# Handshake semaphores of the general (per-tile) edge path: an initial credit from the vector engine and rebased wait values

A Trainium2 kernel in raw Bass, reviewed for correctness before it was run.

## The reference

~~~python
import numpy as np
import jax
import jax.numpy as jnp
def _softmax(x, axis=-1):
    return jax.nn.softmax(x, axis=axis)
def _gelu(x):
    return jax.nn.gelu(x, approximate=True)
def _silu(x):
    return jax.nn.silu(x)
def _sigmoid(x):
    return jax.nn.sigmoid(x)
def _layernorm(x, axis=-1, eps=1e-05):
    m = jnp.mean(x, axis=axis, keepdims=True)
    v = jnp.var(x, axis=axis, keepdims=True)
    return (x - m) / jnp.sqrt(v + eps)
def _scatter_add(tgt, idx, src, axis=0):
    return tgt.at[idx].add(src)
def _segment_sum(src, seg, n):
    return jax.ops.segment_sum(src, seg, n)
kernel_name = 'mk_gnn_resnorm_d2_gnn_r32_2594b8'
def setup_inputs(seed: int=0):
    np.random.seed(seed)
    _w = jnp.asarray
    def _rec_inputs():
        import jax
        import jax.numpy as jnp
        _gk = jax.random.key(seed)
        x = -0.0009044 + 1 * jax.random.normal(jax.random.fold_in(_gk, 1), (3125, 16), jnp.float32)
        _s = jax.random.randint(jax.random.fold_in(_gk, 2), (50000,), 0, 3125, jnp.int32)
        _d = jax.random.randint(jax.random.fold_in(_gk, 3), (50000,), 0, 3125, jnp.int32)
        _loop = jnp.arange(3125, dtype=jnp.int32)
        src = jnp.concatenate([_s, _d, _loop])
        dst = jnp.concatenate([_d, _s, _loop])
        _o = jnp.argsort(dst, stable=True)
        src = src[_o]
        dst = dst[_o]
        edge_attr_13 = 2.91757e-06 + 0.999892 * jax.random.normal(jax.random.fold_in(_gk, 12), (103125, 13), jnp.float32)
        return (x, src, dst, edge_attr_13)
    x, src, dst, edge_attr_13 = _rec_inputs()
    def _L0_gnn_setup():
        import jax, jax.numpy as jnp
        import numpy as np
        N_NODES = 3125
        N_EDGES = 100000
        FEAT = 16
        def gcn_conv(x, src, dst, W, b):
            n = x.shape[0]
            loop = jnp.arange(n, dtype=src.dtype)
            s = jnp.concatenate([src, loop])
            d = jnp.concatenate([dst, loop])
            deg = jax.ops.segment_sum(jnp.ones_like(d, dtype=x.dtype), d, num_segments=n)
            dinv = jnp.where(deg > 0, jax.lax.rsqrt(deg), 0.0)
            norm = dinv[s] * dinv[d]
            h = x @ W
            msg = h[s] * norm[:, None]
            out = jax.ops.segment_sum(msg, d, num_segments=n)
            return out + b
        key = jax.random.key(seed)
        k1, k2, k3, k4 = jax.random.split(key, 4)
        scale = 1.0 / np.sqrt(FEAT)
        return {'x': jax.random.normal(k1, (N_NODES, FEAT), dtype=jnp.float32), 'edge_index': jax.random.randint(k2, (2, N_EDGES), 0, N_NODES, dtype=jnp.int64) if jax.config.jax_enable_x64 else jax.random.randint(k2, (2, N_EDGES), 0, N_NODES, dtype=jnp.int32), 'W1': jax.random.normal(k3, (FEAT, 16), dtype=jnp.float32) * scale, 'b1': jnp.zeros((16,), dtype=jnp.float32), 'W2': jax.random.normal(k4, (16, FEAT), dtype=jnp.float32) * scale, 'b2': jnp.zeros((FEAT,), dtype=jnp.float32)}
    _L0_gnn_all = _L0_gnn_setup()
    _L0_gnn_in = {k: v for k, v in _L0_gnn_all.items() if k in ('W1', 'b1', 'W2', 'b2')}
    del _L0_gnn_all
    def _L1_gnn_setup():
        import jax, jax.numpy as jnp
        import numpy as np
        N = 50000
        E = 25000
        NC = 16
        FDIM = 13
        HID = 32
        NREPEATS = 2
        def _gru_cell(x, h, w_ih, w_hh, b_ih, b_hh):
            gi = x @ w_ih.T + b_ih
            gh = h @ w_hh.T + b_hh
            i_r, i_z, i_n = jnp.split(gi, 3, axis=1)
            h_r, h_z, h_n = jnp.split(gh, 3, axis=1)
            r = jax.nn.sigmoid(i_r + h_r)
            z = jax.nn.sigmoid(i_z + h_z)
            n = jnp.tanh(i_n + r * h_n)
            return (1.0 - z) * n + z * h
        key = jax.random.key(seed)
        ks = jax.random.split(key, 10)
        hx = jax.random.normal(ks[0], (N, NC), dtype=jnp.float32)
        edgefeats = jax.random.normal(ks[1], (E, FDIM), dtype=jnp.float32)
        edge_src = jax.random.randint(ks[2], (E,), 0, N, dtype=jnp.int32)
        edge_dst = jax.random.randint(ks[3], (E,), 0, N, dtype=jnp.int32)
        fnet_w1 = jax.random.normal(ks[4], (FDIM, HID), dtype=jnp.float32) * (1.0 / np.sqrt(FDIM))
        fnet_b1 = jnp.zeros((HID,), dtype=jnp.float32)
        fnet_w2 = jax.random.normal(ks[5], (HID, NC * NC), dtype=jnp.float32) * (0.1 / np.sqrt(HID))
        fnet_b2 = jnp.zeros((NC * NC,), dtype=jnp.float32)
        gru_w_ih = jax.random.normal(ks[6], (3 * NC, NC), dtype=jnp.float32) * (1.0 / np.sqrt(NC))
        gru_w_hh = jax.random.normal(ks[7], (3 * NC, NC), dtype=jnp.float32) * (1.0 / np.sqrt(NC))
        gru_b_ih = jnp.zeros((3 * NC,), dtype=jnp.float32)
        gru_b_hh = jnp.zeros((3 * NC,), dtype=jnp.float32)
        return {'hx': hx, 'edgefeats': edgefeats, 'edge_src': edge_src, 'edge_dst': edge_dst, 'fnet_w1': fnet_w1, 'fnet_b1': fnet_b1, 'fnet_w2': fnet_w2, 'fnet_b2': fnet_b2, 'gru_w_ih': gru_w_ih, 'gru_w_hh': gru_w_hh, 'gru_b_ih': gru_b_ih, 'gru_b_hh': gru_b_hh}
    _L1_gnn_all = _L1_gnn_setup()
    _L1_gnn_in = {k: v for k, v in _L1_gnn_all.items() if k in ('fnet_w1', 'fnet_b1', 'fnet_w2', 'fnet_b2', 'gru_w_ih', 'gru_w_hh', 'gru_b_ih', 'gru_b_hh')}
    del _L1_gnn_all
    return {'x': x, 'src': src, 'dst': dst, 'edge_attr_13': edge_attr_13, 'L0_gnn_W1': _L0_gnn_in['W1'], 'L0_gnn_b1': _L0_gnn_in['b1'], 'L0_gnn_W2': _L0_gnn_in['W2'], 'L0_gnn_b2': _L0_gnn_in['b2'], 'L1_gnn_fnet_w1': _L1_gnn_in['fnet_w1'], 'L1_gnn_fnet_b1': _L1_gnn_in['fnet_b1'], 'L1_gnn_fnet_w2': _L1_gnn_in['fnet_w2'], 'L1_gnn_fnet_b2': _L1_gnn_in['fnet_b2'], 'L1_gnn_gru_w_ih': _L1_gnn_in['gru_w_ih'], 'L1_gnn_gru_w_hh': _L1_gnn_in['gru_w_hh'], 'L1_gnn_gru_b_ih': _L1_gnn_in['gru_b_ih'], 'L1_gnn_gru_b_hh': _L1_gnn_in['gru_b_hh']}
def reference(x, src, dst, edge_attr_13, L0_gnn_W1, L0_gnn_b1, L0_gnn_W2, L0_gnn_b2, L1_gnn_fnet_w1, L1_gnn_fnet_b1, L1_gnn_fnet_w2, L1_gnn_fnet_b2, L1_gnn_gru_w_ih, L1_gnn_gru_w_hh, L1_gnn_gru_b_ih, L1_gnn_gru_b_hh):
    import jax
    import jax.numpy as jnp
    def _L0_gnn_ref(x, edge_index, W1, b1, W2, b2):
        import jax, jax.numpy as jnp
        import numpy as np
        N_NODES = 3125
        N_EDGES = 100000
        FEAT = 16
        def gcn_conv(x, src, dst, W, b):
            n = x.shape[0]
            loop = jnp.arange(n, dtype=src.dtype)
            s = jnp.concatenate([src, loop])
            d = jnp.concatenate([dst, loop])
            deg = jax.ops.segment_sum(jnp.ones_like(d, dtype=x.dtype), d, num_segments=n)
            dinv = jnp.where(deg > 0, jax.lax.rsqrt(deg), 0.0)
            norm = dinv[s] * dinv[d]
            h = x @ W
            msg = h[s] * norm[:, None]
            out = jax.ops.segment_sum(msg, d, num_segments=n)
            return out + b
        src, dst = (edge_index[0], edge_index[1])
        h = gcn_conv(x, src, dst, W1, b1)
        h = jax.nn.relu(h)
        out = gcn_conv(h, src, dst, W2, b2)
        return out
    def _L1_gnn_ref(hx, edgefeats, edge_src, edge_dst, fnet_w1, fnet_b1, fnet_w2, fnet_b2, gru_w_ih, gru_w_hh, gru_b_ih, gru_b_hh):
        import jax, jax.numpy as jnp
        import numpy as np
        N = 50000
        E = 25000
        NC = 16
        FDIM = 13
        HID = 32
        NREPEATS = 2
        def _gru_cell(x, h, w_ih, w_hh, b_ih, b_hh):
            gi = x @ w_ih.T + b_ih
            gh = h @ w_hh.T + b_hh
            i_r, i_z, i_n = jnp.split(gi, 3, axis=1)
            h_r, h_z, h_n = jnp.split(gh, 3, axis=1)
            r = jax.nn.sigmoid(i_r + h_r)
            z = jax.nn.sigmoid(i_z + h_z)
            n = jnp.tanh(i_n + r * h_n)
            return (1.0 - z) * n + z * h
        n_nodes, nc = hx.shape
        w = jax.nn.relu(edgefeats @ fnet_w1 + fnet_b1) @ fnet_w2 + fnet_b2
        W = w.reshape(-1, nc, nc)
        deg = jax.ops.segment_sum(jnp.ones((edge_dst.shape[0],), hx.dtype), edge_dst, num_segments=n_nodes)
        inv_deg = 1.0 / jnp.maximum(deg, 1.0)
        for _ in range(NREPEATS):
            xj = hx[edge_src]
            m = jnp.einsum('ei,eio->eo', xj, W)
            agg = jax.ops.segment_sum(m, edge_dst, num_segments=n_nodes)
            agg = agg * inv_deg[:, None]
            hx = _gru_cell(agg, hx, gru_w_ih, gru_w_hh, gru_b_ih, gru_b_hh)
        return hx
    edge_index = jnp.stack([src, dst])
    x = _layernorm(x + _L0_gnn_ref(x, edge_index, L0_gnn_W1, L0_gnn_b1, L0_gnn_W2, L0_gnn_b2), axis=-1)
    x = _layernorm(x + _L1_gnn_ref(x, edge_attr_13, src, dst, L1_gnn_fnet_w1, L1_gnn_fnet_b1, L1_gnn_fnet_w2, L1_gnn_fnet_b2, L1_gnn_gru_w_ih, L1_gnn_gru_w_hh, L1_gnn_gru_b_ih, L1_gnn_gru_b_hh), axis=-1)
    return x
_drawn_inputs = setup_inputs
def setup_inputs(seed=0):
    import zlib
    import numpy as np
    out = dict(_drawn_inputs(seed))
    spreads = {'L0_gnn_b1': (0.0, 0.1),
     'L0_gnn_b2': (0.0, 0.1),
     'L1_gnn_fnet_b1': (0.0, 0.8),
     'L1_gnn_fnet_b2': (0.0, 0.275),
     'L1_gnn_gru_b_ih': (0.0, 0.1),
     'L1_gnn_gru_b_hh': (0.0, 0.287)}
    factors = {'edge_attr_13': 3.961, 'L1_gnn_fnet_w1': 3.917, 'L1_gnn_fnet_w2': 2.815}
    for name, (base, spread) in spreads.items():
        noise = np.random.default_rng([zlib.crc32(name.encode()), seed]).standard_normal(out[name].shape)
        drawn = base * np.exp(spread * noise) if base else spread * noise
        out[name] = jnp.asarray(drawn.astype(out[name].dtype))
    for name, factor in factors.items():
        out[name] = (out[name] * factor).astype(out[name].dtype)
    return out
~~~

## The kernel before

This version passed the check below.

~~~python
import concourse.bass as bass
from concourse import mybir
from contextlib import ExitStack
NODES, FEAT, EDGES, EDGE_FEAT, HIDDEN = 3125, 16, 103125, 13, 32
P = 125
NT = NODES // P
TILES = EDGES // P
CH = 11
CHUNKS = TILES // CH
WIN = 8
SLOTS = CH * WIN
SPAN = 64
BLK = 456
BLOCKS = 7
ACCW = BLK * BLOCKS
GATES = 3 * FEAT
CW = CH * HIDDEN
XW = CH * WIN * FEAT
PAIRS = 35
DEG, GCN1, GCN2, GRU1, GRU2 = range(5)
def gnn_kernel(nc, x_in, src_in, dst_in, first_in, edge_t, w1_in, b1_in, gw1_in, gb1_in, gw2_in, gb2_in,
               w2_in, b2_in, wih_t, whh_t, bih_in, bhh_in, ident_in, iota_in, slot_in, out):
    f32, i32 = mybir.dt.float32, mybir.dt.int32
    ALU, ACT, AX = mybir.AluOpType, mybir.ActivationFunctionType, mybir.AxisListType
    ds = bass.ds
    ctx = ExitStack()
    with ctx:
        def sb(name, shape, dt=f32):
            return ctx.enter_context(nc.sbuf_tensor(name, shape, dt))
        def sem(name):
            return ctx.enter_context(nc.semaphore(name))
        src_i = sb("src_i", [P, TILES], i32)
        dst_i = sb("dst_i", [P, TILES], i32)
        dst_f = sb("dst_f", [P, TILES])
        onehot = sb("onehot", [P, TILES, WIN])
        hidden = sb("hidden", [P, TILES * HIDDEN])
        slot_node = sb("slot_node", [SLOTS, CHUNKS])
        first_i = sb("first_i", [CH, CHUNKS], i32)
        first_f = sb("first_f", [CH + 1, CHUNKS])
        ident = sb("ident", [P, P])
        iota = sb("iota", [P, BLK])
        slot_matrix = sb("slot_matrix", [CH + 1, SLOTS])
        ones = sb("ones", [P, P])
        w1b1 = sb("w1b1", [EDGE_FEAT + 1, HIDDEN])
        w2q = sb("w2q", [128, 4, FEAT])
        b2m = sb("b2m", [FEAT, FEAT])
        w2row = sb("w2row", [HIDDEN, FEAT * FEAT])
        b2row = sb("b2row", [1, FEAT * FEAT])
        gw = [sb("gw1", [FEAT, FEAT]), sb("gw2", [FEAT, FEAT])]
        gb = [sb("gb1", [P, FEAT]), sb("gb2", [P, FEAT])]
        wih = sb("wih", [FEAT, GATES])
        whh = sb("whh", [FEAT, GATES])
        bih = sb("bih", [P, GATES])
        bhh = sb("bhh", [P, GATES])
        idx = [sb(f"idx{s}", [P, CH], i32) for s in range(2)]
        xsrc = [sb(f"xsrc{s}", [P, CH, FEAT]) for s in range(2)]
        hidden_ring = [sb(f"hidden_ring{s}", [P, CW]) for s in range(2)]
        sums_sb = [sb(f"sums_sb{s}", [128, CW]) for s in range(2)]
        xsum_sb = [sb(f"xsum_sb{s}", [FEAT, SLOTS]) for s in range(2)]
        slots_sb = [sb(f"slots_sb{s}", [SLOTS, FEAT]) for s in range(2)]
        place = [sb(f"place{s}", [SLOTS, SPAN]) for s in range(2)]
        scratch = sb("scratch", [P, 3 * NT * GATES])
        edges_sb = [scratch[0:EDGE_FEAT + 1, s * CH * P:(s + 1) * CH * P] for s in range(2)]
        xwin = [scratch[:, s * XW:(s + 1) * XW] for s in range(2)]
        wide = scratch[:, 0:ACCW]
        gate_i, gate_h, gate_n = (scratch[:, k * NT * GATES:(k + 1) * NT * GATES]
                                  .rearrange("p (t g) -> p t g", g=GATES) for k in range(3))
        acc = sb("acc", [FEAT, ACCW])
        table_t = sb("table_t", [FEAT, NODES])
        x0 = sb("x0", [P, NT, FEAT])
        x1 = sb("x1", [P, NT, FEAT])
        table = sb("table", [P, NT, FEAT])
        y = sb("y", [P, NT, FEAT])
        z = sb("z", [P, NT, FEAT])
        dinv = sb("dinv", [P, NT, 1])
        inv_deg = sb("inv_deg", [P, NT, 1])
        stat = sb("stat", [P, NT, 1])
        var = sb("var", [P, NT, 1])
        worst = sb("worst", [P, 4])
        flag_f = sb("flag_f", [1, 1])
        flag_i = sb("flag_i", [1, 1], i32)
        g_idx = sb("g_idx", [P, 1], i32)
        g_x = sb("g_x", [P, FEAT])
        g_hidden = sb("g_hidden", [P, HIDDEN])
        g_hidden_t = sb("g_hidden_t", [HIDDEN, P])
        g_prod = sb("g_prod", [P, FEAT, FEAT])
        g_msg = sb("g_msg", [P, FEAT])
        bank = [ctx.enter_context(nc.psum_tensor(f"bank{i}", [128, 512], f32)) for i in range(8)]
        sum_bank, slot_bank, place_bank, mlp_bank = bank[0:2], bank[2:4], bank[4:6], bank[6:8]
        tables = [None] + [nc.dram_tensor(f"table_dram{k}", [NODES, FEAT], f32).ap() for k in range(1, 5)]
        ints_in = sem("ints_in")
        consts_in = sem("consts_in")
        edges_in = [sem(f"edges_in{s}") for s in range(2)]
        ones_set = sem("ones_set")
        dst_ready = sem("dst_ready")
        bases_ready = sem("bases_ready")
        flags_sum = sem("flags_sum")
        flag_ready = sem("flag_ready")
        v_step = sem("v_step")
        onehot_ready = sem("onehot_ready")
        acc_zero = sem("acc_zero")
        idx_ready = sem("idx_ready")
        gather_turn = sem("gather_turn")
        gathered = [None] + [[sem(f"gathered{k}_{s}") for s in range(2)] for k in range(1, 5)]
        xwin_ready = sem("xwin_ready")
        place_ready = sem("place_ready")
        summed = sem("summed")
        xsum_copied = sem("xsum_copied")
        slotted = sem("slotted")
        slots_copied = sem("slots_copied")
        placed = sem("placed")
        added = sem("added")
        mlp_done = sem("mlp_done")
        hidden_ready = sem("hidden_ready")
        hidden_copied = sem("hidden_copied")
        g_idx_ready = sem("g_idx_ready")
        g_gathered = [None] + [sem(f"g_gathered{k}") for k in range(1, 5)]
        g_hidden_copied = sem("g_hidden_copied")
        g_transposed = sem("g_transposed")
        g_hidden_ready = sem("g_hidden_ready")
        g_weights = sem("g_weights")
        g_prod_ready = sem("g_prod_ready")
        g_msg_ready = sem("g_msg_ready")
        g_wide_ready = sem("g_wide_ready")
        g_blocks = sem("g_blocks")
        g_added = sem("g_added")
        table_ready = sem("table_ready")
        table_stored = sem("table_stored")
        table_turned = sem("table_turned")
        table_t_ready = sem("table_t_ready")
        node_sums = sem("node_sums")
        node_hidden = sem("node_hidden")
        node_free = sem("node_free")
        rz_in = sem("rz_in")
        rz_out = sem("rz_out")
        n_in = sem("n_in")
        n_out = sem("n_out")
        sqrt_in = sem("sqrt_in")
        sqrt_out = sem("sqrt_out")
        out_ready = sem("out_ready")
        out_stored = sem("out_stored")
        N_CONSTS = 20
        ROOTS = (DEG, GCN2, GRU2)
        def steps(eng, step):
            for c in range(3):
                step(c, c % 2)
            with eng.Fori(0, PAIRS) as i:
                step(i * 2 + 3, 1)
                step(i * 2 + 4, 0)
            for c in (73, 74):
                step(c, c % 2)
        def acc_view(t):
            return acc[:, 0:NODES].rearrange("f (p t) -> f t p", t=NT)[:, t, :]
        block = ctx.enter_context(nc.Block())
        @block.sync
        def _(sp):
            sp.dma_start(dst_i[:, :], dst_in).then_inc(ints_in, 16)
            sp.dma_start(first_i[:, :], first_in).then_inc(ints_in, 16)
            sp.dma_start(src_i[:, :], src_in).then_inc(ints_in, 16)
            loads = [(ident[:, :], ident_in), (iota[:, :], iota_in), (slot_matrix[:, :], slot_in),
                     (x0[:, :, :], x_in.rearrange("(p t) f -> p t f", t=NT)),
                     (w1b1[0:EDGE_FEAT, :], w1_in), (w1b1[EDGE_FEAT:EDGE_FEAT + 1, :], b1_in),
                     (b2m[:, :], b2_in.rearrange("a (i o) -> (a i) o", o=FEAT)), (b2row[:, :], b2_in),
                     (w2row[:, :], w2_in), (gw[0][:, :], gw1_in), (gw[1][:, :], gw2_in),
                     (wih[:, :], wih_t), (whh[:, :], whh_t)]
            loads += [(w2q[q * HIDDEN:(q + 1) * HIDDEN, :, :],
                       w2_in[:, q * 64:(q + 1) * 64].rearrange("k (i o) -> k i o", o=FEAT)) for q in range(4)]
            loads += [(gb[0][:, :], gb1_in.to_broadcast([P, FEAT])), (gb[1][:, :], gb2_in.to_broadcast([P, FEAT])),
                      (bih[:, :], bih_in.to_broadcast([P, GATES])), (bhh[:, :], bhh_in.to_broadcast([P, GATES]))]
            assert len(loads) == N_CONSTS + 1
            for to, what in loads:
                sp.dma_start(to, what).then_inc(consts_in, 16)
            sp.wait_ge(ones_set, 1)
            def load_edges(c, s):
                if not isinstance(c, int) or c >= 2:
                    sp.wait_ge(mlp_done, c - 1)
                sp.dma_start(edges_sb[s][0:EDGE_FEAT, :], edge_t[:, ds(c * (CH * P), CH * P)]).then_inc(edges_in[s], 16)
            for k in range(1, 5):
                sp.wait_ge(table_ready, k)
                sp.dma_start(tables[k].rearrange("(p t) f -> p t f", t=NT), table[:, :, :]).then_inc(table_stored, 16)
                if k == GCN1:
                    steps(sp, load_edges)
            sp.wait_ge(table_stored, 64)
            sp.wait_ge(out_ready, 1)
            sp.dma_start(out.rearrange("(p t) f -> p t f", t=NT), y[:, :, :]).then_inc(out_stored, 16)
            sp.wait_ge(out_stored, 16)
        @block.gpsimd
        def _(pool):
            pool.wait_ge(flag_ready, 1)
            general = pool.value_load(flag_i[0:1, 0:1], min_val=0, max_val=1)
            for ph in range(GCN1, GRU2 + 1):
                pool.wait_ge(table_stored, 16 * ph)
                with pool.If(general < 1):
                    def gather(c, s):
                        pool.wait_ge(idx_ready, c + (1 + (ph - 1) * CHUNKS))
                        if not isinstance(c, int) or c >= 2:
                            pool.wait_ge(summed, c + (ph * CHUNKS - 1))
                        pool.sem_inc(gather_turn, 1)
                        for j in range(CH):
                            pool.indirect_dma_start(
                                out=xsrc[s][:, j, :], out_offset=None, in_=tables[ph],
                                in_offset=bass.IndirectOffsetOnAxis(ap=idx[s][:, j:j + 1], axis=0)
                            ).then_inc(gathered[ph][s], 16)
                    steps(pool, gather)
                with pool.Else():
                    with pool.Fori(0, TILES) as t:
                        pool.wait_ge(g_idx_ready, t + (1 + (ph - 1) * TILES))
                        pool.sem_inc(gather_turn, 1)
                        pool.indirect_dma_start(
                            out=g_x[:, :], out_offset=None, in_=tables[ph],
                            in_offset=bass.IndirectOffsetOnAxis(ap=g_idx[:, 0:1], axis=0)
                        ).then_inc(g_gathered[ph], 16)
                pool.nop()
        @block.scalar
        def _(act):
            act.wait_ge(flag_ready, 1)
            general = act.value_load(flag_i[0:1, 0:1], min_val=0, max_val=1)
            def relu_hidden(c, s):
                act.wait_ge(mlp_done, c + 1)
                nc.scalar.activation(hidden[:, ds(c * CW, CW)], mlp_bank[s][0:P, 0:CW], ACT.Relu).then_inc(hidden_ready, 1)
            def copy_hidden(ph, c, s):
                if not isinstance(c, int) or c >= 2:
                    act.wait_ge(summed, c + (ph * CHUNKS - 1))
                nc.scalar.activation(hidden_ring[s][:, :], hidden[:, ds(c * CW, CW)], ACT.Copy).then_inc(hidden_copied, 1)
            def copy_sums(ph, c, s):
                act.wait_ge(summed, c + (1 + ph * CHUNKS))
                if not isinstance(c, int) or c >= 2:
                    act.wait_ge(slotted, c + (ph * CHUNKS - 1))
                if ph >= GRU1:
                    nc.scalar.activation(sums_sb[s][:, :], sum_bank[s][:, 0:CW], ACT.Copy)
                nc.scalar.activation(xsum_sb[s][:, :], sum_bank[s][0:FEAT, CW:CW + SLOTS], ACT.Copy).then_inc(xsum_copied, 1)
            def copy_slots(ph, c, s):
                act.wait_ge(slotted, c + (1 + ph * CHUNKS))
                if not isinstance(c, int) or c >= 2:
                    act.wait_ge(placed, c + (ph * CHUNKS - 1))
                nc.scalar.activation(slots_sb[s][:, :], slot_bank[s][0:SLOTS, 0:FEAT], ACT.Copy).then_inc(slots_copied, 1)
            for ph in range(DEG, GRU2 + 1):
                if ph == GRU1:
                    act.wait_ge(hidden_ready, CHUNKS)
                if ph > DEG:
                    act.wait_ge(table_turned, ph)
                    for b in range(7):
                        w = min(4, NT - 4 * b) * P
                        last = nc.scalar.activation(table_t[:, 4 * b * P:4 * b * P + w], bank[b][0:FEAT, 0:w], ACT.Copy)
                    last.then_inc(table_t_ready, 1)
                with act.If(general < 1):
                    def step(c, s):
                        if ph == GCN1:
                            relu_hidden(c, s)
                        if ph >= GRU1:
                            copy_hidden(ph, c, s)
                        copy_sums(ph, c, s)
                        if not isinstance(c, int) or c >= 1:
                            copy_slots(ph, c - 1, 1 - s)
                    steps(act, step)
                    copy_slots(ph, CHUNKS - 1, 0)
                with act.Else():
                    if ph == GCN1:
                        steps(act, relu_hidden)
                    if ph >= GRU1:
                        with act.Fori(0, TILES) as t:
                            act.wait_ge(g_transposed, t + (1 + (ph - GRU1) * TILES))
                            nc.scalar.activation(g_hidden_t[:, :], bank[7][0:HIDDEN, 256:256 + P], ACT.Copy).then_inc(g_hidden_ready, 1)
                act.nop()
                if ph >= GRU1:
                    act.wait_ge(rz_in, ph - GRU1 + 1)
                    nc.scalar.activation(gate_i[:, :, 0:32], gate_i[:, :, 0:32], ACT.Sigmoid).then_inc(rz_out, 1)
                    act.wait_ge(n_in, ph - GRU1 + 1)
                    nc.scalar.activation(gate_n[:, :, 0:16], gate_n[:, :, 0:16], ACT.Tanh).then_inc(n_out, 1)
                if ph in ROOTS:
                    act.wait_ge(sqrt_in, ROOTS.index(ph) + 1)
                    nc.scalar.activation(var[:, :, :], var[:, :, :], ACT.Sqrt).then_inc(sqrt_out, 1)
        @block.vector
        def _(dve):
            chained = [0]
            def link(ins):
                chained[0] += 1
                ins.then_inc(v_step, 1)
                dve.wait_ge(v_step, chained[0])
            nc.vector.memset(ones[:, :], 1.0)
            link(nc.vector.memset(first_f[:, :], 1.0))
            nc.vector.memset(scratch[0:EDGE_FEAT + 1, 0:2 * CH * P], 1.0).then_inc(ones_set, 1)
            dve.wait_ge(ints_in, 48)
            nc.vector.tensor_copy(first_f[0:CH, :], first_i[:, :])
            nc.vector.tensor_copy(dst_f[:, :], dst_i[:, :]).then_inc(dst_ready, 1)
            dve.wait_ge(dst_ready, 1)
            dve.wait_ge(consts_in, 16 * (N_CONSTS + 1))
            dve.wait_ge(bases_ready, 1)
            half = 35 * CH
            rel = hidden[:, 0:TILES]
            from_chunk = hidden[:, TILES:2 * TILES]
            for n0, n1, b in ((0, half, 0), (half, TILES, 1)):
                base = bank[b][0:P, 0:n1 - n0]
                nc.vector.tensor_tensor(rel[:, n0:n1], dst_f[:, n0:n1], base, ALU.subtract)
                chunk_base = base.rearrange("p (c j) -> p c j", j=CH)[:, :, 0:1].to_broadcast([P, (n1 - n0) // CH, CH])
                last = nc.vector.tensor_tensor(from_chunk[:, n0:n1].rearrange("p (c j) -> p c j", j=CH),
                                               dst_f[:, n0:n1].rearrange("p (c j) -> p c j", j=CH), chunk_base, ALU.subtract)
            link(last)
            nc.vector.tensor_copy(slot_node[:, :], bank[2][0:SLOTS, 0:CHUNKS])
            nc.vector.tensor_tensor(onehot[:, :, :], rel.rearrange("p (t o) -> p t o", o=1).to_broadcast([P, TILES, WIN]),
                                    iota[:, 0:WIN].rearrange("p (o w) -> p o w", o=1).to_broadcast([P, TILES, WIN]),
                                    ALU.is_equal).then_inc(onehot_ready, 1)
            nc.vector.tensor_reduce(worst[:, 0:1], rel, AX.X, ALU.max)
            nc.vector.tensor_reduce(worst[:, 1:2], from_chunk, AX.X, ALU.max)
            nc.vector.tensor_reduce(worst[:, 2:3], rel, AX.X, ALU.min)
            link(nc.vector.tensor_reduce(worst[:, 3:4], from_chunk, AX.X, ALU.min))
            nc.vector.tensor_scalar(worst[:, 0:1], worst[:, 0:1], float(WIN), None, ALU.is_ge)
            nc.vector.tensor_scalar(worst[:, 1:2], worst[:, 1:2], float(SPAN), None, ALU.is_ge)
            link(nc.vector.tensor_scalar(worst[:, 2:4], worst[:, 2:4], 0.0, None, ALU.is_lt))
            link(nc.vector.tensor_reduce(var[:, 0, :], worst[:, :], AX.X, ALU.max))
            nc.vector.tensor_copy(stat[:, 0, :], var[:, 0, :]).then_inc(flags_sum, 1)
            dve.wait_ge(flags_sum, 2)
            link(nc.vector.tensor_scalar(flag_f[:, :], bank[3][0:1, 0:1], 0.5, None, ALU.is_ge))
            link(nc.vector.tensor_copy(flag_i[:, :], flag_f[:, :]))
            dve.nop().then_inc(flag_ready, 1)
            general = dve.value_load(flag_i[0:1, 0:1], min_val=0, max_val=1)
            def add_placed(ph, c, s):
                first = dve.value_load(dst_i[0:1, ds(c * CH, 1) if not isinstance(c, int) else slice(c * CH, c * CH + 1)],
                                       min_val=0, max_val=NODES - 1)
                dve.wait_ge(placed, c + (1 + ph * CHUNKS))
                if not isinstance(c, int) or c >= 1:
                    dve.wait_ge(added, c + ph * CHUNKS)
                window = acc[:, ds(first, SPAN)]
                nc.vector.tensor_tensor(window, window, place_bank[s][0:FEAT, 0:SPAN], ALU.add).then_inc(added, 1)
            def make_place(ph, c, s):
                if not isinstance(c, int) or c >= 2:
                    dve.wait_ge(placed, c + (ph * CHUNKS - 1))
                nc.vector.tensor_scalar(place[s][:, :], iota[0:SLOTS, 0:SPAN], slot_node[:, ds(c, 1)], None,
                                        ALU.is_equal).then_inc(place_ready, 1)
            def widen(ph, c, s, users):
                dve.wait_ge(gathered[ph][s], users * (16 * CH))
                if ph >= GRU1:
                    if not isinstance(c, int) or c >= 2:
                        dve.wait_ge(summed, c + (ph * CHUNKS - 1))
                    nc.vector.tensor_tensor(
                        xwin[s].rearrange("p (j n i) -> p j n i", n=WIN, i=FEAT),
                        xsrc[s][:, :, :].rearrange("p j (o i) -> p j o i", o=1).to_broadcast([P, CH, WIN, FEAT]),
                        onehot[:, ds(c * CH, CH), :].rearrange("p j (n o) -> p j n o", o=1).to_broadcast([P, CH, WIN, FEAT]),
                        ALU.mult).then_inc(xwin_ready, 1)
            def normalise(to, turn):
                link(nc.vector.tensor_reduce(stat[:, :, :], y[:, :, :], AX.X, ALU.add))
                link(nc.vector.tensor_scalar(stat[:, :, :], stat[:, :, :], 1.0 / FEAT, None, ALU.mult))
                link(nc.vector.tensor_tensor(y[:, :, :], y[:, :, :], stat[:, :, :].to_broadcast([P, NT, FEAT]), ALU.subtract))
                link(nc.vector.tensor_tensor(z[:, :, :], y[:, :, :], y[:, :, :], ALU.mult))
                link(nc.vector.tensor_reduce(var[:, :, :], z[:, :, :], AX.X, ALU.add))
                nc.vector.tensor_scalar(var[:, :, :], var[:, :, :], 1.0 / FEAT, 1e-5, ALU.mult, ALU.add).then_inc(sqrt_in, 1)
                dve.wait_ge(sqrt_out, turn)
                link(nc.vector.reciprocal(var[:, :, :], var[:, :, :]))
                return nc.vector.tensor_tensor(to, y[:, :, :], var[:, :, :].to_broadcast([P, NT, FEAT]), ALU.mult)
            for ph in range(DEG, GRU2 + 1):
                link(nc.vector.memset(acc[:, :], 0.0))
                with dve.If(general < 1):
                    def step(c, s, users):
                        if ph > DEG:
                            if c is not None and not (isinstance(c, int) and c == CHUNKS - 1):
                                other = users - 1 if s == 0 else users
                                if not isinstance(c, int) or c >= 1:
                                    dve.wait_ge(gathered[ph][1 - s], other * (16 * CH))
                                nc.vector.tensor_copy(idx[1 - s][:, :], src_i[:, ds(c * CH + CH, CH)]).then_inc(idx_ready, 1)
                            widen(ph, c, s, users)
                        make_place(ph, c, s)
                        if not isinstance(c, int) or c >= 2:
                            add_placed(ph, c - 2, s)
                    if ph > DEG:
                        nc.vector.tensor_copy(idx[0][:, :], src_i[:, 0:CH]).then_inc(idx_ready, 1)
                    for c in range(3):
                        step(c, c % 2, c // 2 + 1)
                    with dve.Fori(0, PAIRS) as i:
                        step(i * 2 + 3, 1, i + 2)
                        step(i * 2 + 4, 0, i + 3)
                    for c in (73, 74):
                        step(c, c % 2, c // 2 + 1)
                    add_placed(ph, 73, 1)
                    add_placed(ph, 74, 0)
                    dve.wait_ge(added, (ph + 1) * CHUNKS)
                with dve.Else():
                    if ph == GCN1:
                        dve.wait_ge(mlp_done, CHUNKS)
                    with dve.Fori(0, TILES) as t:
                        if ph > DEG:
                            dve.wait_ge(g_blocks, t + ph * TILES)
                            nc.vector.tensor_copy(g_idx[:, :], src_i[:, ds(t, 1)]).then_inc(g_idx_ready, 1)
                        if ph >= GRU1:
                            dve.wait_ge(g_transposed, t + (ph - GRU1) * TILES)
                            nc.vector.tensor_copy(g_hidden[:, :], hidden[:, ds(t * HIDDEN, HIDDEN)]).then_inc(g_hidden_copied, 1)
                        dve.wait_ge(g_blocks, t + ph * TILES)
                        for b in range(BLOCKS):
                            last = nc.vector.tensor_scalar(wide[:, b * BLK:(b + 1) * BLK], iota[:, :], float(b * BLK),
                                                           dst_f[:, ds(t, 1)], ALU.add, ALU.is_equal)
                        last.then_inc(g_wide_ready, 1)
                        if ph > DEG:
                            dve.wait_ge(g_gathered[ph], t * 16 + 16)
                        if ph >= GRU1:
                            dve.wait_ge(g_weights, t + (1 + (ph - GRU1) * TILES))
                            nc.vector.tensor_tensor(g_prod[:, :, :], bank[7][0:P, 0:FEAT * FEAT].rearrange("p (i o) -> p i o", o=FEAT),
                                                    g_x[:, :].rearrange("p (i o) -> p i o", o=1).to_broadcast([P, FEAT, FEAT]),
                                                    ALU.mult).then_inc(g_prod_ready, 1)
                            dve.wait_ge(g_prod_ready, t + (1 + (ph - GRU1) * TILES))
                            nc.vector.tensor_reduce(g_msg[:, :], g_prod[:, :, :].rearrange("p i o -> p o i"), AX.X, ALU.add).then_inc(g_msg_ready, 1)
                        dve.wait_ge(g_blocks, t + (1 + ph * TILES))
                        dve.wait_ge(g_added, t + ph * TILES)
                        for b in range(BLOCKS):
                            part = acc[:, b * BLK:(b + 1) * BLK]
                            last = nc.vector.tensor_tensor(part, part, bank[b][0:FEAT, 0:BLK], ALU.add)
                        last.then_inc(g_added, 1)
                    dve.wait_ge(g_added, (ph + 1) * TILES)
                dve.nop().then_inc(node_free, 1)
                dve.wait_ge(node_sums, ph + 1)
                if ph == DEG:
                    count = bank[7][0:P, 0:NT * FEAT].rearrange("p (t f) -> p t f", f=FEAT)[:, :, 0:1]
                    nc.vector.tensor_scalar(stat[:, :, :], count, 1.0, None, ALU.max)
                    nc.vector.tensor_scalar(var[:, :, :], count, 1.0, None, ALU.add).then_inc(sqrt_in, 1)
                    dve.wait_ge(sqrt_out, 1)
                    link(nc.vector.reciprocal(dinv[:, :, :], var[:, :, :]))
                    link(nc.vector.reciprocal(inv_deg[:, :, :], stat[:, :, :]))
                    nc.vector.tensor_tensor(table[:, :, :], x0[:, :, :], dinv[:, :, :].to_broadcast([P, NT, FEAT]),
                                            ALU.mult).then_inc(table_ready, 1)
                elif ph <= GCN2:
                    conv = bank[7][0:P, 0:NT * FEAT].rearrange("p (t f) -> p t f", f=FEAT)
                    link(nc.vector.tensor_tensor(y[:, :, :], conv, dinv[:, :, :].to_broadcast([P, NT, FEAT]), ALU.mult))
                    link(nc.vector.tensor_tensor(y[:, :, :], y[:, :, :], gb[ph - GCN1][:, :].rearrange("p (o f) -> p o f", o=1)
                                                 .to_broadcast([P, NT, FEAT]), ALU.add))
                    dve.wait_ge(table_stored, 16 * ph)
                    dve.wait_ge(table_turned, ph)
                    if ph == GCN1:
                        link(nc.vector.tensor_scalar(y[:, :, :], y[:, :, :], 0.0, None, ALU.max))
                        nc.vector.tensor_tensor(table[:, :, :], y[:, :, :], dinv[:, :, :].to_broadcast([P, NT, FEAT]),
                                                ALU.mult).then_inc(table_ready, 1)
                    else:
                        link(nc.vector.tensor_tensor(y[:, :, :], y[:, :, :], x0[:, :, :], ALU.add))
                        link(normalise(x1[:, :, :], 2))
                        nc.vector.tensor_copy(table[:, :, :], x1[:, :, :]).then_inc(table_ready, 1)
                else:
                    def wide3(ap, w):
                        return ap.to_broadcast([P, NT, w])
                    def bias(ap, w):
                        return ap.rearrange("p (o g) -> p o g", o=1).to_broadcast([P, NT, w])
                    for b in range(3):
                        t0, t1 = 10 * b, min(10 * b + 10, NT)
                        w = (t1 - t0) * GATES
                        nc.vector.tensor_tensor(gate_i[:, t0:t1, :], bank[b][0:P, 0:w].rearrange("p (t g) -> p t g", g=GATES),
                                                inv_deg[:, t0:t1, :].to_broadcast([P, t1 - t0, GATES]), ALU.mult)
                        last = nc.vector.tensor_tensor(gate_h[:, t0:t1, :], bank[3 + b][0:P, 0:w].rearrange("p (t g) -> p t g", g=GATES),
                                                       bhh[:, :].rearrange("p (o g) -> p o g", o=1).to_broadcast([P, t1 - t0, GATES]), ALU.add)
                    link(last)
                    link(nc.vector.tensor_tensor(gate_i[:, :, :], gate_i[:, :, :], bias(bih[:, :], GATES), ALU.add))
                    nc.vector.tensor_tensor(gate_i[:, :, 0:32], gate_i[:, :, 0:32], gate_h[:, :, 0:32], ALU.add).then_inc(rz_in, 1)
                    dve.wait_ge(rz_out, ph - GRU1 + 1)
                    link(nc.vector.tensor_tensor(gate_n[:, :, 0:16], gate_i[:, :, 0:16], gate_h[:, :, 32:48], ALU.mult))
                    nc.vector.tensor_tensor(gate_n[:, :, 0:16], gate_n[:, :, 0:16], gate_i[:, :, 32:48], ALU.add).then_inc(n_in, 1)
                    dve.wait_ge(n_out, ph - GRU1 + 1)
                    link(nc.vector.tensor_tensor(y[:, :, :], table[:, :, :], gate_n[:, :, 0:16], ALU.subtract))
                    link(nc.vector.tensor_tensor(y[:, :, :], y[:, :, :], gate_i[:, :, 16:32], ALU.mult))
                    link(nc.vector.tensor_tensor(y[:, :, :], y[:, :, :], gate_n[:, :, 0:16], ALU.add))
                    if ph == GRU1:
                        dve.wait_ge(table_stored, 16 * ph)
                        dve.wait_ge(table_turned, ph)
                        nc.vector.tensor_copy(table[:, :, :], y[:, :, :]).then_inc(table_ready, 1)
                    else:
                        link(nc.vector.tensor_tensor(y[:, :, :], y[:, :, :], x1[:, :, :], ALU.add))
                        link(normalise(z[:, :, :], 3))
                        nc.vector.tensor_copy(y[:, :, :], z[:, :, :]).then_inc(out_ready, 1)
        @block.tensor
        def _(pe):
            mm = nc.tensor.matmul
            pe.wait_ge(dst_ready, 1)
            pe.wait_ge(consts_in, 16 * (N_CONSTS + 1))
            half = 35 * CH
            mm(bank[0][0:P, 0:half], ones[0:1, :], dst_f[0:1, 0:half], start=True, stop=True)
            mm(bank[1][0:P, 0:TILES - half], ones[0:1, :], dst_f[0:1, half:TILES], start=True, stop=True)
            mm(bank[2][0:SLOTS, 0:CHUNKS], slot_matrix[:, :], first_f[:, :], start=True, stop=True).then_inc(bases_ready, 1)
            pe.wait_ge(flags_sum, 1)
            mm(bank[3][0:1, 0:1], stat[:, 0, :], ones[:, 0:1], start=True, stop=True).then_inc(flags_sum, 1)
            pe.wait_ge(flag_ready, 1)
            general = pe.value_load(flag_i[0:1, 0:1], min_val=0, max_val=1)
            pe.wait_ge(onehot_ready, 1)
            def edge_mlp(c, s, users):
                pe.wait_ge(edges_in[s], users * 16)
                if not isinstance(c, int) or c >= 2:
                    pe.wait_ge(hidden_ready, c - 1)
                for j in range(CH):
                    last = mm(mlp_bank[s][0:P, j * HIDDEN:(j + 1) * HIDDEN], edges_sb[s][:, j * P:(j + 1) * P],
                              w1b1[:, :], start=True, stop=True)
                last.then_inc(mlp_done, 1)
            def window_sums(ph, c, s, users):
                if not isinstance(c, int) or c >= 2:
                    pe.wait_ge(xsum_copied, c + (ph * CHUNKS - 1))
                if ph == DEG:
                    mm(sum_bank[s][0:FEAT, CW:CW + SLOTS], ones[:, 0:FEAT], onehot[:, ds(c * CH, CH), :],
                       start=True, stop=True).then_inc(summed, 1)
                    return
                pe.wait_ge(gathered[ph][s], users * (16 * CH))
                if ph >= GRU1:
                    pe.wait_ge(xwin_ready, c + (1 + (ph - GRU1) * CHUNKS))
                    pe.wait_ge(hidden_copied, c + (1 + (ph - GRU1) * CHUNKS))
                for j in range(CH):
                    if ph >= GRU1:
                        win = xwin[s][:, j * 128:(j + 1) * 128].rearrange("p (n i) -> p n i", i=FEAT)
                        for q in range(4):
                            mm(sum_bank[s][q * 32:(q + 1) * 32, j * 32:(j + 1) * 32],
                               hidden_ring[s][:, j * HIDDEN:(j + 1) * HIDDEN], win[:, :, q * 4:(q + 1) * 4],
                               start=True, stop=True, tile_position=(0, 32 * q))
                    last = mm(sum_bank[s][0:FEAT, CW + j * WIN:CW + (j + 1) * WIN], xsrc[s][:, j, :],
                              onehot[:, ds(c * CH + j, 1), :], start=True, stop=True)
                last.then_inc(summed, 1)
            def slot_sums(ph, c, s):
                pe.wait_ge(xsum_copied, c + (1 + ph * CHUNKS))
                if not isinstance(c, int) or c >= 2:
                    pe.wait_ge(slots_copied, c + (ph * CHUNKS - 1))
                to = slot_bank[s][0:SLOTS, 0:FEAT]
                if ph >= GRU1:
                    part = sums_sb[s][:, :].rearrange("p (m r) -> p r m", r=4)
                    for r in range(4):
                        mm(to, part[:, r, :], w2q[:, r, :], start=(r == 0), stop=False)
                    mm(to, xsum_sb[s][:, :], b2m[:, :], start=False, stop=True).then_inc(slotted, 1)
                else:
                    mm(to, xsum_sb[s][:, :], ident[0:FEAT, 0:FEAT], start=True, stop=True).then_inc(slotted, 1)
            def place_slots(ph, c, s):
                pe.wait_ge(slots_copied, c + (1 + ph * CHUNKS))
                pe.wait_ge(place_ready, c + (1 + ph * CHUNKS))
                if not isinstance(c, int) or c >= 2:
                    pe.wait_ge(added, c + (ph * CHUNKS - 1))
                mm(place_bank[s][0:FEAT, 0:SPAN], slots_sb[s][:, :], place[s][:, :], start=True, stop=True).then_inc(placed, 1)
            def pe_steps(step):
                for c in range(3):
                    step(c, c % 2, c // 2 + 1)
                with pe.Fori(0, PAIRS) as i:
                    step(i * 2 + 3, 1, i + 2)
                    step(i * 2 + 4, 0, i + 3)
                for c in (73, 74):
                    step(c, c % 2, c // 2 + 1)
            for ph in range(DEG, GRU2 + 1):
                if ph > DEG:
                    pe.wait_ge(table_ready, ph)
                    for t in range(NT):
                        last = mm(bank[t // 4][0:FEAT, (t % 4) * P:(t % 4 + 1) * P], table[:, t, :], ident[:, :],
                                  start=True, stop=True)
                    last.then_inc(table_turned, 1)
                    pe.wait_ge(table_t_ready, ph)
                with pe.If(general < 1):
                    def step(c, s, users):
                        if ph == GCN1:
                            edge_mlp(c, s, users)
                        window_sums(ph, c, s, users)
                        if not isinstance(c, int) or c >= 1:
                            slot_sums(ph, c - 1, 1 - s)
                        if not isinstance(c, int) or c >= 2:
                            place_slots(ph, c - 2, s)
                    if ph == GRU1:
                        pe.wait_ge(hidden_ready, CHUNKS)
                    pe_steps(step)
                    slot_sums(ph, 74, 0)
                    place_slots(ph, 73, 1)
                    place_slots(ph, 74, 0)
                with pe.Else():
                    if ph == GCN1:
                        pe_steps(edge_mlp)
                        pe.wait_ge(hidden_ready, CHUNKS)
                    with pe.Fori(0, TILES) as t:
                        if ph >= GRU1:
                            pe.wait_ge(g_prod_ready, t + (ph - GRU1) * TILES)
                            pe.wait_ge(g_hidden_copied, t + (1 + (ph - GRU1) * TILES))
                            mm(bank[7][0:HIDDEN, 256:256 + P], g_hidden[:, :], ident[:, :],
                               start=True, stop=True).then_inc(g_transposed, 1)
                            pe.wait_ge(g_hidden_ready, t + (1 + (ph - GRU1) * TILES))
                            weights = bank[7][0:P, 0:FEAT * FEAT]
                            mm(weights, g_hidden_t[:, :], w2row[:, :], start=True, stop=False)
                            mm(weights, ones[0:1, :], b2row[:, :], start=False, stop=True).then_inc(g_weights, 1)
                            pe.wait_ge(g_msg_ready, t + (1 + (ph - GRU1) * TILES))
                        if ph > DEG:
                            pe.wait_ge(g_gathered[ph], t * 16 + 16)
                        what = ones[:, 0:FEAT] if ph == DEG else g_x[:, :] if ph <= GCN2 else g_msg[:, :]
                        pe.wait_ge(g_wide_ready, t + (1 + ph * TILES))
                        pe.wait_ge(g_added, t + ph * TILES)
                        for b in range(BLOCKS):
                            last = mm(bank[b][0:FEAT, 0:BLK], what, wide[:, b * BLK:(b + 1) * BLK], start=True, stop=True)
                        last.then_inc(g_blocks, 1)
                pe.nop()
                pe.wait_ge(node_free, ph + 1)
                if ph == DEG:
                    for t in range(NT):
                        last = mm(bank[7][0:P, t * FEAT:(t + 1) * FEAT], acc_view(t), ident[0:FEAT, 0:FEAT], start=True, stop=True)
                    last.then_inc(node_sums, 1)
                elif ph <= GCN2:
                    for t in range(NT):
                        to = bank[7][0:P, t * FEAT:(t + 1) * FEAT]
                        mm(to, acc_view(t), gw[ph - GCN1][:, :], start=True, stop=False)
                        last = mm(to, table_t[:, t * P:(t + 1) * P], gw[ph - GCN1][:, :], start=False, stop=True)
                    last.then_inc(node_sums, 1)
                else:
                    for t in range(NT):
                        at = slice((t % 10) * GATES, (t % 10 + 1) * GATES)
                        mm(bank[t // 10][0:P, at], acc_view(t), wih[:, :], start=True, stop=True)
                        last = mm(bank[3 + t // 10][0:P, at], table_t[:, t * P:(t + 1) * P], whh[:, :], start=True, stop=True)
                    last.then_inc(node_sums, 1)
def kernel(**inputs):
    import numpy as np
    import concourse.bacc as bacc
    from concourse.bass_utils import run_bass_kernel_spmd
    def flat(name, shape):
        return np.ascontiguousarray(np.asarray(inputs[name]).reshape(shape))
    def turned(name, shape):
        return np.ascontiguousarray(np.asarray(inputs[name]).reshape(shape).T)
    slot_matrix = np.concatenate([np.kron(np.eye(CH), np.ones((1, WIN))), np.tile(np.arange(WIN), (1, CH))])
    slot_matrix[0] -= 1
    arrays = {
        "x": flat("x", (NODES, FEAT)),
        "src": turned("src", (TILES, P)), "dst": turned("dst", (TILES, P)),
        "first": np.ascontiguousarray(np.asarray(inputs["dst"])[::P].reshape(CHUNKS, CH).T),
        "edge_t": turned("edge_attr_13", (EDGES, EDGE_FEAT)),
        "w1": flat("L1_gnn_fnet_w1", (EDGE_FEAT, HIDDEN)), "b1": flat("L1_gnn_fnet_b1", (1, HIDDEN)),
        "gw1": flat("L0_gnn_W1", (FEAT, FEAT)), "gb1": flat("L0_gnn_b1", (1, FEAT)),
        "gw2": flat("L0_gnn_W2", (FEAT, FEAT)), "gb2": flat("L0_gnn_b2", (1, FEAT)),
        "w2": flat("L1_gnn_fnet_w2", (HIDDEN, FEAT * FEAT)), "b2": flat("L1_gnn_fnet_b2", (1, FEAT * FEAT)),
        "wih_t": turned("L1_gnn_gru_w_ih", (GATES, FEAT)), "whh_t": turned("L1_gnn_gru_w_hh", (GATES, FEAT)),
        "bih": flat("L1_gnn_gru_b_ih", (1, GATES)), "bhh": flat("L1_gnn_gru_b_hh", (1, GATES)),
        "ident": np.eye(P, dtype=np.float32),
        "iota": np.tile(np.arange(BLK, dtype=np.float32), (P, 1)),
        "slot_matrix": slot_matrix.astype(np.float32),
    }
    nc = bacc.Bacc("TRN2", target_bir_lowering=False, num_devices=1)
    args = [nc.dram_tensor(f"in_{n}", a.shape, mybir.dt.from_np(a.dtype), kind="ExternalInput").ap()
            for n, a in arrays.items()]
    out = nc.dram_tensor("out", (NODES, FEAT), mybir.dt.float32, kind="ExternalOutput").ap()
    gnn_kernel(nc, *args, out)
    r = run_bass_kernel_spmd(nc, [{f"in_{n}": a for n, a in arrays.items()}], core_ids=[0])
    return r.results[0]["out"]
~~~

## The change

The general path, used when the edge windows do not fit, passes its buffers between the tensor, vector, scalar and Pool engines through counting semaphores. Four of them (`g_blocks`, `g_added`, `g_transposed`, `g_prod_ready`) also act as "buffer is free" signals, whose first wait asked for zero. The change gives each one initial credit from the vector engine and raises every wait on them by one. The first trip then takes a real credit like every later trip, and the order between engines stays as it was.

~~~diff
--- before.py
+++ after.py
@@ -258,9 +258,9 @@
                     if ph == GCN1:
                         steps(act, relu_hidden)
                     if ph >= GRU1:
                         with act.Fori(0, TILES) as t:
-                            act.wait_ge(g_transposed, t + (1 + (ph - GRU1) * TILES))
+                            act.wait_ge(g_transposed, t + (2 + (ph - GRU1) * TILES))
                             nc.scalar.activation(g_hidden_t[:, :], bank[7][0:HIDDEN, 256:256 + P], ACT.Copy).then_inc(g_hidden_ready, 1)
                 act.nop()
                 if ph >= GRU1:
                     act.wait_ge(rz_in, ph - GRU1 + 1)
@@ -276,8 +276,10 @@
             def link(ins):
                 chained[0] += 1
                 ins.then_inc(v_step, 1)
                 dve.wait_ge(v_step, chained[0])
+            for free in (g_blocks, g_added, g_transposed, g_prod_ready):
+                dve.sem_inc(free, 1)
             nc.vector.memset(ones[:, :], 1.0)
             link(nc.vector.memset(first_f[:, :], 1.0))
             nc.vector.memset(scratch[0:EDGE_FEAT + 1, 0:2 * CH * P], 1.0).then_inc(ones_set, 1)
             dve.wait_ge(ints_in, 48)
@@ -377,14 +379,14 @@
                     if ph == GCN1:
                         dve.wait_ge(mlp_done, CHUNKS)
                     with dve.Fori(0, TILES) as t:
                         if ph > DEG:
-                            dve.wait_ge(g_blocks, t + ph * TILES)
+                            dve.wait_ge(g_blocks, t + (1 + ph * TILES))
                             nc.vector.tensor_copy(g_idx[:, :], src_i[:, ds(t, 1)]).then_inc(g_idx_ready, 1)
                         if ph >= GRU1:
-                            dve.wait_ge(g_transposed, t + (ph - GRU1) * TILES)
+                            dve.wait_ge(g_transposed, t + (1 + (ph - GRU1) * TILES))
                             nc.vector.tensor_copy(g_hidden[:, :], hidden[:, ds(t * HIDDEN, HIDDEN)]).then_inc(g_hidden_copied, 1)
-                        dve.wait_ge(g_blocks, t + ph * TILES)
+                        dve.wait_ge(g_blocks, t + (1 + ph * TILES))
                         for b in range(BLOCKS):
                             last = nc.vector.tensor_scalar(wide[:, b * BLK:(b + 1) * BLK], iota[:, :], float(b * BLK),
                                                            dst_f[:, ds(t, 1)], ALU.add, ALU.is_equal)
                         last.then_inc(g_wide_ready, 1)
@@ -394,17 +396,17 @@
                             dve.wait_ge(g_weights, t + (1 + (ph - GRU1) * TILES))
                             nc.vector.tensor_tensor(g_prod[:, :, :], bank[7][0:P, 0:FEAT * FEAT].rearrange("p (i o) -> p i o", o=FEAT),
                                                     g_x[:, :].rearrange("p (i o) -> p i o", o=1).to_broadcast([P, FEAT, FEAT]),
                                                     ALU.mult).then_inc(g_prod_ready, 1)
-                            dve.wait_ge(g_prod_ready, t + (1 + (ph - GRU1) * TILES))
+                            dve.wait_ge(g_prod_ready, t + (2 + (ph - GRU1) * TILES))
                             nc.vector.tensor_reduce(g_msg[:, :], g_prod[:, :, :].rearrange("p i o -> p o i"), AX.X, ALU.add).then_inc(g_msg_ready, 1)
-                        dve.wait_ge(g_blocks, t + (1 + ph * TILES))
-                        dve.wait_ge(g_added, t + ph * TILES)
+                        dve.wait_ge(g_blocks, t + (2 + ph * TILES))
+                        dve.wait_ge(g_added, t + (1 + ph * TILES))
                         for b in range(BLOCKS):
                             part = acc[:, b * BLK:(b + 1) * BLK]
                             last = nc.vector.tensor_tensor(part, part, bank[b][0:FEAT, 0:BLK], ALU.add)
                         last.then_inc(g_added, 1)
-                    dve.wait_ge(g_added, (ph + 1) * TILES)
+                    dve.wait_ge(g_added, 1 + (ph + 1) * TILES)
                 dve.nop().then_inc(node_free, 1)
                 dve.wait_ge(node_sums, ph + 1)
                 if ph == DEG:
                     count = bank[7][0:P, 0:NT * FEAT].rearrange("p (t f) -> p t f", f=FEAT)[:, :, 0:1]
@@ -557,9 +559,9 @@
                         pe_steps(edge_mlp)
                         pe.wait_ge(hidden_ready, CHUNKS)
                     with pe.Fori(0, TILES) as t:
                         if ph >= GRU1:
-                            pe.wait_ge(g_prod_ready, t + (ph - GRU1) * TILES)
+                            pe.wait_ge(g_prod_ready, t + (1 + (ph - GRU1) * TILES))
                             pe.wait_ge(g_hidden_copied, t + (1 + (ph - GRU1) * TILES))
                             mm(bank[7][0:HIDDEN, 256:256 + P], g_hidden[:, :], ident[:, :],
                                start=True, stop=True).then_inc(g_transposed, 1)
                             pe.wait_ge(g_hidden_ready, t + (1 + (ph - GRU1) * TILES))
@@ -570,9 +572,9 @@
                         if ph > DEG:
                             pe.wait_ge(g_gathered[ph], t * 16 + 16)
                         what = ones[:, 0:FEAT] if ph == DEG else g_x[:, :] if ph <= GCN2 else g_msg[:, :]
                         pe.wait_ge(g_wide_ready, t + (1 + ph * TILES))
-                        pe.wait_ge(g_added, t + ph * TILES)
+                        pe.wait_ge(g_added, t + (1 + ph * TILES))
                         for b in range(BLOCKS):
                             last = mm(bank[b][0:FEAT, 0:BLK], what, wide[:, b * BLK:(b + 1) * BLK], start=True, stop=True)
                         last.then_inc(g_blocks, 1)
                 pe.nop()
~~~

## The check

The check is the build for the chip, then a run in the instruction-level simulator with its race detector on. The run must end, and the outputs must be finite and agree with the reference within bounds. The ways it can end:

A. it passes
B. a data race: two accesses to the same memory (SBUF, PSUM or DRAM) that nothing orders, a PSUM bank conflict among them
C. a semaphore race: a wait that different increments can meet, or an increment or clear that is not ordered with a wait and can change what the wait sees
D. deadlock or hang: instructions wait on each other for ever, whether the build finds the cycle, the simulator stops, or the run times out
E. NaN or inf turns up in an output or on the way
F. wrong values: finite, but they differ from the reference by more than the check allows
G. a read of memory that was never written or still holds another tile's data, or an access out of bounds
H. the build refuses the kernel: no space, an operand or instruction that the hardware rules do not allow, or a check of the builder such as low-precision accumulation
I. the chip stops the program with an error

## The review, before the run

**Every wait on the four semaphores.** A wait left at its old value would admit its consumer one trip early. A wait raised twice would hang.
- `g_blocks`: PE adds one per trip. DVE has three waits. The two free waits, before `g_idx` and before `wide`, are now `t + (1 + ph * TILES)`. The data wait before the `acc` additions is now `t + (2 + ph * TILES)`. No other engine waits on it.
- `g_added`: DVE adds one per trip. DVE's in-loop wait and PE's wait are both `t + (1 + ph * TILES)`. DVE's exit wait is `1 + (ph + 1) * TILES`.
- `g_transposed`: PE adds one per trip in the two GRU phases. ACT's data wait is now `t + (2 + ...)`, and DVE's free wait on `g_hidden` is `t + (1 + ...)`.
- `g_prod_ready`: DVE adds one per trip. Its own wait before the reduce is `t + (2 + ...)`, and PE's free wait is `t + (1 + ...)`.

No wait on these four is missed. The other general-path semaphores (`g_wide_ready`, `g_hidden_copied`, `g_hidden_ready`, `g_weights`, `g_msg_ready`, `g_idx_ready`, `g_gathered`) get no credit and keep their values.

**One trip with numbers, GRU1, t = 0.** `g_blocks` holds 1 + 3·825 = 2476, and DVE waits for 2476 before `g_idx` and `wide`. `g_transposed` holds 1: DVE's wait for 1 passes, while ACT's wait for 2 needs PE's transpose. `g_prod_ready` holds 1: PE's wait for 1 passes, and DVE's reduce waits for 2, its own product. PE's wait for `g_added` at 2476 passes. PE raises `g_blocks` to 2477, which DVE's addition awaits.

At t = 1 every target rises by one, so each reused buffer still waits for its previous user. At the end of GRU2 `g_added` is 4126 and the wait is 1 + 5·825 = 4126. There is no deadlock and no early entry.

**Order of the credit against other increments.** This place deserves the least trust, because `g_blocks` and `g_transposed` now have two incrementing engines. DVE runs `dve.sem_inc(free, 1)` first in its program. PE passes `pe.wait_ge(dst_ready, 1)` and `pe.wait_ge(flag_ready, 1)`, both raised later by DVE, before its loops. ACT also passes `flag_ready` first. The credit therefore precedes every PE increment and every wait. `flags_sum` was already raised by two engines in an ordered way and passed. For `g_added` and `g_prod_ready` both increments are DVE's, in program order.

**Which path the check runs.** Mean in-degree is 33. A 125-edge tile spans about five nodes against `WIN = 8`. A 1375-edge chunk spans about 42 nodes against `SPAN = 64`. The flag is 0, so these waits are skipped and only the four credits execute. An unused `sem_inc` is harmless: `gather_turn` is raised and never waited on.

**Build.** `sem_inc` is already used on Pool with the same arguments. The wait expressions keep the form loop variable plus integer, with no larger set of distinct values per loop. 4126 is far below `g_gathered`'s 13200.

**Reuse, PSUM, numerics.** No operand, bank, shape or dtype changes. Bank 7 holds both the transpose at columns 256 and up and the weights. PE's next transpose still waits for DVE's read through `g_prod_ready`, and PE's weights matmul waits for ACT's read through `g_hidden_ready`. That order meets the Trainium skill's "PSUM — Partial Sum Buffer" rule that two engines must not touch one bank and quadrant at once. The `v_step` chain is untouched because the credits do not go through `link`. The fast path's arithmetic is identical.

Chances: A 91%, B 1%, C 3%, D 2%, E 0.3%, F 0.7%, G 0.3%, H 1.5%, I 0.2%.

Forecast: A

## The result

The version passed the check.

## Which parts matter

Each of these was run through the same check:

- the change without its part at lines 381 to 386 (from `dve.wait_ge(g_blocks, t + ph * TILES)`) of the kernel before: passed the check
- the change without its part at lines 398 to 401 (from `dve.wait_ge(g_prod_ready, t + (1 + (ph - GRU1) * TILES))`) of the kernel before: passed the check
- the change without its part at lines 561 to 574 (from `pe.wait_ge(g_prod_ready, t + (ph - GRU1) * TILES)`) of the kernel before: passed the check

## Why

**What the check executed.** The Pool, ACT, DVE and PE programs each read `flag_i` and branch on `general < 1`; SP does not. Every raised wait, on DVE, ACT and PE, sits in an `Else` block or in a loop inside one. Mean in-degree is 103125 / 3125 = 33, so on average eight nodes hold far more than the 125 edges of a tile, and 64 nodes far more than the 1375 edges of a chunk. The flag should therefore be 0. The new code that runs is then only `dve.sem_inc(free, 1)`, four times, on semaphores that nothing waits on in that path.

**A run that supports this.** Take the change without its part at lines 398 to 401. At DEG, t = 0, the data wait falls back to `t + (1 + ph * TILES)` = 1, which the credit alone meets. `g_added` then waits for 0. In the general path DVE would add `bank[b][0:FEAT, 0:BLK]` without waiting for PE. Nothing ordered before those additions has written `bank[4]` to `bank[6]`, and `bank[1]` holds 825 − 385 = 440 of the 456 columns. That is a race and a possible read of unwritten PSUM. The run passed, so this loop was evidently not run.

**The general path, by counting only (not run).** Each of the four counters starts at 1, and every wait rose by 1.
- `g_blocks`: after ph phases and t trips it holds 1 + 825·ph + t. The free waits ask for exactly that. The data wait asks for one more, which PE's `last.then_inc(g_blocks, 1)` supplies.
- `g_added`: both in-loop waits ask for 1 + 825·ph + t. The exit wait asks for 1 + 825·(ph + 1), which the 825th trip supplies.
- `g_transposed`: ACT's `t + (2 + ...)` needs this trip's transpose.
- `g_prod_ready`: DVE's `t + (2 + ...)` needs its own product.

**Order of the credits.** They come first in DVE's program. PE increments `g_blocks` and `g_transposed` only after `pe.wait_ge(flag_ready, 1)`, and ACT waits there too; DVE raises it later.

**Small slips (not run).**
- Without the credits, DVE at DEG, t = 0 would stop before writing `wide`, waiting for `g_blocks` to reach 1. PE raises `g_blocks` only after `g_wide_ready` reaches 1, which DVE raises after that stop. Neither could go on in the general path.
- With ACT's wait left at `t + 1`, the credit would let it copy bank 7 before the transpose.

**The other two parts.**
- Lines 381 to 386 are free waits already implied. The data wait of trip t − 1 asked for (t − 1) + 2 = t + 1, the same value. The `g_transposed` wait is covered by `g_weights`, which PE raises after the transpose. Left at their old values they would still be safe by count.
- In lines 561 to 574, the `g_prod_ready` wait is covered by `g_msg_ready` of the previous trip. The `g_added` wait would lean on DVE finishing its additions before the later `wide` write that raises `g_wide_ready`.

**Not settled.** All three partial runs pass, by the argument above on a path that skips these lines. They show nothing about whether the rebased waits are needed, or about the general path under the race detector. No run is shown without the credits, ACT's wait or the exit wait.

## On a chip

The simulator pass says nothing about the rebased general path on a chip, since the evidence points to its loops not being executed. On the fast path the change adds four semaphore increments at the head of DVE's program. This rests on the code; no chip run is shown.

## The review in hindsight

The forecast was right. The deciding step was the section on which path the check runs: "The flag is 0, so these waits are skipped and only the four credits execute." The later pass without lines 398 to 401 supports it, because in the general path that version would have read PSUM without waiting for PE. The list of every wait per semaphore and the `flag_ready` ordering also hold.

One sentence was too broad: "A wait left at its old value would admit its consumer one trip early." For DVE's free waits on `g_blocks` this is not so. The data wait of the trip before, `t + (2 + ph * TILES)`, already asked for the same number, so the old values would not have let DVE in early. The density argument used means only; it has a wide margin, but the review did not work that margin out.

## What to carry to other kernels

When a counting semaphore is given a starting credit, list every wait on it on every engine. Separate the waits that need this trip's increment from those that need the last trip's, since a data wait left unraised can be met, through the credit, before this trip's increment.
Then find which branch the test data takes. Here a version with data waits left low still passed, so the pass is no evidence for the branch that holds them.
Before calling a free wait essential, see whether an earlier wait on the same engine already implies it.
